# Rework of the final FFN down-projection stage: buffering depth, unit size, loop structure and division of work between engines

A Trainium2 kernel in raw Bass, reviewed for correctness before it was run.

## The reference

~~~python
import numpy as np
import jax
import jax.numpy as jnp
def _softmax(x, axis=-1):
    return jax.nn.softmax(x, axis=axis)
def _gelu(x):
    return jax.nn.gelu(x, approximate=True)
def _silu(x):
    return jax.nn.silu(x)
def _sigmoid(x):
    return jax.nn.sigmoid(x)
def _layernorm(x, axis=-1, eps=1e-05):
    m = jnp.mean(x, axis=axis, keepdims=True)
    v = jnp.var(x, axis=axis, keepdims=True)
    return (x - m) / jnp.sqrt(v + eps)
def _scatter_add(tgt, idx, src, axis=0):
    return tgt.at[idx].add(src)
def _segment_sum(src, seg, n):
    return jax.ops.segment_sum(src, seg, n)
kernel_name = 'mk_audio_tower_d1_tok_audfeat1024_r4_3d906a'
def setup_inputs(seed: int=0):
    np.random.seed(seed)
    _w = jnp.asarray
    def _rec_inputs():
        import jax
        import jax.numpy as jnp
        _rk = jax.random.key(seed)
        x = -0.000125008 + 0.999885 * jax.random.normal(jax.random.fold_in(_rk, 1), (32, 750, 256), jnp.float32)
        return x
    x = _rec_inputs()
    def _L0_tok_setup():
        import jax, jax.numpy as jnp
        from jax import lax
        import numpy as np
        B, L, D, J = (8, 1024, 256, 6)
        K = 2 * J
        PAD = (K - 2) // 2
        EPS = 1e-05
        def _conv1d(x, W, b):
            y = lax.conv_general_dilated(x, W, window_strides=(2,), padding=((PAD, PAD),), dimension_numbers=('NCH', 'OIH', 'NCH'))
            return y + b[None, :, None]
        key = jax.random.key(seed)
        ks = jax.random.split(key, 6)
        fan = 1.0 / np.sqrt(D * K)
        h = jax.random.normal(ks[0], (B, L, D), dtype=jnp.float32)
        W1 = jax.random.uniform(ks[1], (D, D, K), jnp.float32, -fan, fan)
        b1 = jax.random.uniform(ks[2], (D,), jnp.float32, -fan, fan)
        W2 = jax.random.uniform(ks[3], (D, D, K), jnp.float32, -fan, fan)
        b2 = jax.random.uniform(ks[4], (D,), jnp.float32, -fan, fan)
        gamma = jnp.ones((D,), jnp.float32)
        beta = jnp.zeros((D,), jnp.float32)
        adpfactor = jnp.float32(1.0)
        return {'h': h, 'W1': W1, 'b1': b1, 'W2': W2, 'b2': b2, 'gamma': gamma, 'beta': beta, 'adpfactor': adpfactor}
    _L0_tok_all = _L0_tok_setup()
    _L0_tok_in = {k: v for k, v in _L0_tok_all.items() if k in ('W1', 'b1', 'W2', 'b2', 'gamma', 'beta', 'adpfactor')}
    del _L0_tok_all
    def _L0_attn_setup():
        import jax, jax.numpy as jnp
        import numpy as np
        FEATS = 256
        HEAD = 16
        HEAD_DIM = FEATS // HEAD
        EPS = 1e-12
        def _l2norm(t):
            n = jnp.sqrt(jnp.sum(t * t, axis=-1, keepdims=True))
            return t / jnp.maximum(n, EPS)
        key = jax.random.key(seed)
        ks = jax.random.split(key, 10)
        s = 0.02
        inp = {'x': jax.random.normal(ks[0], (4, 512, FEATS), dtype=jnp.float32), 'Wq': jax.random.normal(ks[1], (FEATS, FEATS), dtype=jnp.float32) * s, 'bq': jnp.zeros((FEATS,), dtype=jnp.float32), 'Wk': jax.random.normal(ks[2], (FEATS, FEATS), dtype=jnp.float32) * s, 'bk': jnp.zeros((FEATS,), dtype=jnp.float32), 'Wv': jax.random.normal(ks[3], (FEATS, FEATS), dtype=jnp.float32) * s, 'bv': jnp.zeros((FEATS,), dtype=jnp.float32), 'Wo': jax.random.normal(ks[4], (FEATS, FEATS), dtype=jnp.float32) * s, 'bo': jnp.zeros((FEATS,), dtype=jnp.float32), 'm': jnp.full((HEAD,), 0.5, dtype=jnp.float32)}
        return inp
    _L0_attn_all = _L0_attn_setup()
    _L0_attn_in = {k: v for k, v in _L0_attn_all.items() if k in ('Wq', 'bq', 'Wk', 'bk', 'Wv', 'bv', 'Wo', 'bo', 'm')}
    del _L0_attn_all
    def _L0_ffn_setup():
        import jax, jax.numpy as jnp
        import numpy as np
        BLOCK = 32
        W_BITS = 4
        ACT_BITS = 16
        def act_qdq(x):
            qmax = 2.0 ** (ACT_BITS - 1) - 1.0
            scale = jnp.maximum(jnp.max(jnp.abs(x)) / qmax, 1e-12)
            return jnp.clip(jnp.round(x / scale), -qmax - 1.0, qmax) * scale
        def fixed_qdq_u16(x):
            scale = 1.0 / 65536.0
            return jnp.clip(jnp.round(x / scale), 0.0, 65535.0) * scale
        def lpbq_dequant(w):
            O, I = w.shape
            qmax = 2.0 ** (W_BITS - 1) - 1.0
            wb = w.reshape(O, I // BLOCK, BLOCK)
            s = jnp.maximum(jnp.max(jnp.abs(wb), axis=-1, keepdims=True) / qmax, 1e-12)
            wq = jnp.clip(jnp.round(wb / s), -qmax - 1.0, qmax) * s
            return wq.reshape(O, I)
        key = jax.random.key(seed)
        k1, k2, k3, k4 = jax.random.split(key, 4)
        B, S, H, I = (2, 1024, 256, 768)
        x = jax.random.normal(k1, (B, S, H), jnp.float32)
        w_gate = jax.random.normal(k2, (I, H), jnp.float32) * 0.02
        w_up = jax.random.normal(k3, (I, H), jnp.float32) * 0.02
        w_down = jax.random.normal(k4, (H, I), jnp.float32) * 0.02
        return {'x': x, 'w_gate': w_gate, 'w_up': w_up, 'w_down': w_down}
    _L0_ffn_all = _L0_ffn_setup()
    _L0_ffn_in = {k: v for k, v in _L0_ffn_all.items() if k in ('w_gate', 'w_up', 'w_down')}
    del _L0_ffn_all
    return {'x': x, 'L0_tok_W1': _L0_tok_in['W1'], 'L0_tok_b1': _L0_tok_in['b1'], 'L0_tok_W2': _L0_tok_in['W2'], 'L0_tok_b2': _L0_tok_in['b2'], 'L0_tok_gamma': _L0_tok_in['gamma'], 'L0_tok_beta': _L0_tok_in['beta'], 'L0_tok_adpfactor': _L0_tok_in['adpfactor'], 'L0_attn_Wq': _L0_attn_in['Wq'], 'L0_attn_bq': _L0_attn_in['bq'], 'L0_attn_Wk': _L0_attn_in['Wk'], 'L0_attn_bk': _L0_attn_in['bk'], 'L0_attn_Wv': _L0_attn_in['Wv'], 'L0_attn_bv': _L0_attn_in['bv'], 'L0_attn_Wo': _L0_attn_in['Wo'], 'L0_attn_bo': _L0_attn_in['bo'], 'L0_attn_m': _L0_attn_in['m'], 'L0_ffn_w_gate': _L0_ffn_in['w_gate'], 'L0_ffn_w_up': _L0_ffn_in['w_up'], 'L0_ffn_w_down': _L0_ffn_in['w_down']}
def reference(x, L0_tok_W1, L0_tok_b1, L0_tok_W2, L0_tok_b2, L0_tok_gamma, L0_tok_beta, L0_tok_adpfactor, L0_attn_Wq, L0_attn_bq, L0_attn_Wk, L0_attn_bk, L0_attn_Wv, L0_attn_bv, L0_attn_Wo, L0_attn_bo, L0_attn_m, L0_ffn_w_gate, L0_ffn_w_up, L0_ffn_w_down):
    import jax
    import jax.numpy as jnp
    def _L0_tok_ref(h, W1, b1, W2, b2, gamma, beta, adpfactor):
        import jax, jax.numpy as jnp
        from jax import lax
        import numpy as np
        B, L, D, J = (8, 1024, 256, 6)
        K = 2 * J
        PAD = (K - 2) // 2
        EPS = 1e-05
        def _conv1d(x, W, b):
            y = lax.conv_general_dilated(x, W, window_strides=(2,), padding=((PAD, PAD),), dimension_numbers=('NCH', 'OIH', 'NCH'))
            return y + b[None, :, None]
        x = jnp.transpose(h, (0, 2, 1))
        y1 = jnp.transpose(_conv1d(x, W1, b1), (0, 2, 1))
        y2 = jnp.transpose(_conv1d(x, W2, b2), (0, 2, 1))
        gate = jax.nn.sigmoid(adpfactor * y2)
        x_out = y1 * gate
        mu = jnp.mean(x_out, axis=-1, keepdims=True)
        var = jnp.var(x_out, axis=-1, keepdims=True)
        x_out = (x_out - mu) * lax.rsqrt(var + EPS) * gamma + beta
        return jax.nn.silu(x_out)
    def _L0_attn_ref(x, Wq, bq, Wk, bk, Wv, bv, Wo, bo, m):
        import jax, jax.numpy as jnp
        import numpy as np
        FEATS = 256
        HEAD = 16
        HEAD_DIM = FEATS // HEAD
        EPS = 1e-12
        def _l2norm(t):
            n = jnp.sqrt(jnp.sum(t * t, axis=-1, keepdims=True))
            return t / jnp.maximum(n, EPS)
        b, n, f = x.shape
        def proj(W, bias):
            y = x @ W + bias
            return y.reshape(b, n, HEAD, HEAD_DIM).transpose(0, 2, 1, 3)
        q = _l2norm(proj(Wq, bq))
        k = _l2norm(proj(Wk, bk))
        v = proj(Wv, bv)
        sim = jnp.einsum('bhid,bhjd->bhij', q, k)
        sigma_m = jax.nn.sigmoid(m).reshape(1, HEAD, 1, 1)
        scaling = jnp.asarray(n, dtype=x.dtype) ** sigma_m
        attn = sim / scaling
        out = jnp.einsum('bhij,bhjd->bhid', attn, v)
        out = out.transpose(0, 2, 1, 3).reshape(b, n, f)
        return out @ Wo + bo
    def _L0_ffn_ref(x, w_gate, w_up, w_down):
        import jax, jax.numpy as jnp
        import numpy as np
        BLOCK = 32
        W_BITS = 4
        ACT_BITS = 16
        def act_qdq(x):
            qmax = 2.0 ** (ACT_BITS - 1) - 1.0
            scale = jnp.maximum(jnp.max(jnp.abs(x)) / qmax, 1e-12)
            return jnp.clip(jnp.round(x / scale), -qmax - 1.0, qmax) * scale
        def fixed_qdq_u16(x):
            scale = 1.0 / 65536.0
            return jnp.clip(jnp.round(x / scale), 0.0, 65535.0) * scale
        def lpbq_dequant(w):
            O, I = w.shape
            qmax = 2.0 ** (W_BITS - 1) - 1.0
            wb = w.reshape(O, I // BLOCK, BLOCK)
            s = jnp.maximum(jnp.max(jnp.abs(wb), axis=-1, keepdims=True) / qmax, 1e-12)
            wq = jnp.clip(jnp.round(wb / s), -qmax - 1.0, qmax) * s
            return wq.reshape(O, I)
        x = act_qdq(x)
        up = act_qdq(x @ lpbq_dequant(w_up).T)
        gate = act_qdq(x @ lpbq_dequant(w_gate).T)
        sig = fixed_qdq_u16(jax.nn.sigmoid(gate))
        gate = act_qdq(gate * sig)
        o = act_qdq(gate * up)
        return o @ lpbq_dequant(w_down).T
    h = _L0_tok_ref(x, L0_tok_W1, L0_tok_b1, L0_tok_W2, L0_tok_b2, L0_tok_gamma, L0_tok_beta, L0_tok_adpfactor)
    h = h + _L0_attn_ref(_layernorm(h, axis=-1), L0_attn_Wq, L0_attn_bq, L0_attn_Wk, L0_attn_bk, L0_attn_Wv, L0_attn_bv, L0_attn_Wo, L0_attn_bo, L0_attn_m)
    h = h + _L0_ffn_ref(_layernorm(h, axis=-1), L0_ffn_w_gate, L0_ffn_w_up, L0_ffn_w_down)
    return h
_drawn_inputs = setup_inputs
def setup_inputs(seed=0):
    import zlib
    import numpy as np
    out = dict(_drawn_inputs(seed))
    spreads = {'L0_tok_gamma': (1.0, 0.2),
     'L0_tok_beta': (0.0, 0.1),
     'L0_attn_bq': (0.0, 0.536),
     'L0_attn_bk': (0.0, 0.1),
     'L0_attn_bv': (0.0, 0.1),
     'L0_attn_bo': (0.0, 0.1),
     'L0_attn_m': (0.5, 0.6)}
    factors = {'L0_tok_b1': 2.877, 'L0_tok_b2': 8.0}
    for name, (base, spread) in spreads.items():
        noise = np.random.default_rng([zlib.crc32(name.encode()), seed]).standard_normal(out[name].shape)
        drawn = base * np.exp(spread * noise) if base else spread * noise
        out[name] = jnp.asarray(drawn.astype(out[name].dtype))
    for name, factor in factors.items():
        out[name] = (out[name] * factor).astype(out[name].dtype)
    return out
~~~

## The kernel before

This version passed the check below.

Parts that the change does not touch are left out, as marked.

~~~python
import math
from contextlib import ExitStack
import concourse.bass as bass
from concourse import mybir
F32, F32R = mybir.dt.float32, mybir.dt.float32r
I16, U16, I32 = mybir.dt.int16, mybir.dt.uint16, mybir.dt.int32
ACT = mybir.ActivationFunctionType
ALU = mybir.AluOpType
RMAX = bass.bass_isa.ReduceOp.max
AXX = mybir.AxisListType.X
PASSES = ((0, 0), (0, 1), (1, 0))
B, L, D, KC = 32, 750, 256, 12
PAD = (KC - 2) // 2
N = (L + 2 * PAD - KC) // 2 + 1
CH = D // 128
J = KC // 2
TAPS = 3
GRP = J // TAPS
NW = 2 * CH * GRP
UT = 128
ROWS = 384
KINDS = 3
NPAIR = B // 2
NCT = NPAIR * KINDS
XL = 2 * UT + J
SL = UT + 2
OFF = (PAD + 1) // 2, PAD // 2
T, TOK = 3, N // 3
HEADS, HD = 16, 16
LN_EPS = 1e-5
STREAMS = ((0, 2, ALU.subtract, SL), (1, 3, ALU.subtract, SL - 1), (1, 2, ALU.add, UT),
           (2, 1, ALU.subtract, UT), (4, 5, ALU.add, UT), (5, 4, ALU.subtract, UT))
NS = len(STREAMS)
USES = ((0, 0), (2, 0), (3, 0), (1, 0)), ((1, 1), (4, 0), (5, 0), (0, 2))
NI = 768
BLK = 32
NTOK = B * N
FT = 500
NFT = NTOK // FT
DT = FT // 2
HT = NI // 128
MT = 2 * HT
QMAX = 32767.0
# ... lines 44 to 50 left out
def conv_tower(nc, a, dram):
    ctx = ExitStack()
    def sb(name, shape, dt=F32):
        return ctx.enter_context(nc.sbuf_tensor(name, shape, dt))
    def sem(name):
        return ctx.enter_context(nc.semaphore(name))
    RING = 3
    with ctx:
# ... lines 59 to 73 left out
        bank = [ctx.enter_context(nc.psum_tensor(f"conv_bank{i}", [128, 512], F32)) for i in range(8)]
# ... lines 75 to 110 left out
        N_PIECES = [len(list(x_pieces(0, kind))) for kind in range(KINDS)]
# ... lines 112 to 293 left out
        def _(pe):
            def conv(s, k):
                m = bank[4 * (k % 2):4 * (k % 2) + 4]
                wait(pe, out_sum, 5 * (s - 1))
                for c in range(CH):
                    pe.wait_ge(s_lo, CH * s + c + 1)
                    for w in range(2 * GRP * c, 2 * GRP * (c + 1)):
# ... lines 301 to 303 left out
                        for f, (st, shift) in enumerate(USES[grp]):
                            for i, (a_, b_) in enumerate(PASSES):
                                mm = pe.matmul(m[f][:], s_part[a_][ring(k, c)][:, ph, st, shift:shift + UT],
                                               conv_w[b_][:, w, f], start=(w == 0 and i == 0),
                                               stop=(w == NW - 1 and i == 2))
                    mm.then_inc(half_done, 1)
            for s in range(2 * KINDS):
                conv(s, s)
# ... lines 312 to 314 left out
def attention(nc, a, dram, x_max):
    ctx = ExitStack()
    def sb(name, shape, dt=F32):
        return ctx.enter_context(nc.sbuf_tensor(name, shape, dt))
    def sem(name):
        return ctx.enter_context(nc.semaphore(name))
    with ctx:
# ... lines 322 to 346 left out
        bank = [ctx.enter_context(nc.psum_tensor(f"att_bank{i}", [128, 512], F32)) for i in range(8)]
        XNT, QT = bank[0:2], bank[0:2]
        QK = bank[2], bank[4], bank[5]
        V01, V2, MWO, HEADM = bank[3], bank[6], bank[7], bank[5]
        XN3T = bank[2], bank[4]
        ATT = bank[3], bank[6]
# ... lines 353 to 367 left out
        N_CONSTS = 8
        def steps(run, eng, last=4):
            for s in range(6):
                run(s, s % 2, lambda k, s=s: s >= k)
# ... lines 372 to 374 left out
            for s in range(B, B + last):
                run(s, s % 2, lambda k, s=s: s - k < B)
        def stored(par, count):
            return 8 * (count - par)
        block = ctx.enter_context(nc.Block())
        @block.sync
        def _(sp):
            rows = dram["hx"].rearrange("s p e k d -> (s p e) k d").rearrange("(b n) k d -> b n k d", n=ROWS)
            def load(dst, n, k, sem_):
                sp.dma_start(dst, rows[bass.ds(n, 1), 0:N, k].rearrange("b (t p) d -> p (b t) d", p=TOK)
                             ).then_inc(sem_, 16)
            def run(s, par, has):
                if has(0):
                    wait_alone(sp, xnT_done, 2 * (s - 1), sp_seen)
                    load(xn[:, par], s, 1, xn_in[par])
                if has(2):
                    wait_alone(sp, h2_ready, 2 * (s - 3), sp_seen)
                    load(h_bo[:, par], s - 2, 0, h_in[par])
                if has(4):
                    m = s - 4
                    wait_alone(sp, h2_ready, 2 * m + 2, sp_seen)
                    sp.dma_start(dram["h2"][bass.ds(m, 1)].rearrange("b t p d -> p (b t) d"), h2[:, par]
                                 ).then_inc(h2_stored[par], 16)
                if has(5):
                    m, mp = s - 5, 1 - par
                    wait_alone(sp, xn3T_ready, 2 * m + 2, sp_seen)
                    sp.dma_start(dram["xn3T"][:, :, bass.ds(m * N, N)], xn3T[:, mp]).then_inc(xn3T_stored[mp], 16)
            steps(run, sp, 5)
            for par in range(2):
# ... lines 404 to 406 left out
        def _(act):
# ... lines 408 to 415 left out
            act.activation(m_exp[:], m_rep[:], ACT.Sigmoid).then_inc(m_steps, 1)
            act.activation(qkv_w[0][:], qkv_w_raw[:], ACT.Copy).then_inc(qkv_w_hi, 1)
            def run(s, par, has):
                if has(0):
                    wait(act, v_done, 3 * (s - 1))
                    for c in range(CH):
                        act.wait_ge(xnT_done, 2 * s + c + 1)
                        act.activation(xnT[0][par][:, c], XNT[c][:, 0:N], ACT.Copy).then_inc(xnT_hi, 1)
                if has(4):
                    m = s - 4
# ... lines 426 to 436 left out
                if has(3):
                    m = s - 3
                    act.wait_ge(mwo_done, m + 1)
                    wait(act, att_done, 2 * m)
                    act.activation(m_wo[:].rearrange("p c d -> p (c d)"), MWO[:], ACT.Copy).then_inc(mwo_ready, 1)
                if has(4):
                    m = s - 4
                    wait(act, xn3T_stored[par], stored(par, m))
                    wait(act, x_amax_ready, m - 1)
                    for c in range(CH):
                        act.wait_ge(xn3T_done, 2 * m + c + 1)
                        act.activation(xn3T[:, par, c], XN3T[c][:, 0:N], ACT.Copy).then_inc(xn3T_ready, 1)
                if has(1):
                    n = s - 1
                    act.wait_ge(norm2_ready, 4 * n + 4)
                    act.activation(nr[:], norm2[:], ACT.Sqrt).then_inc(root_ready, 1)
                if has(2):
                    n = s - 2
                    wait(act, att_done, 2 * (n - 1))
                    for c in range(CH):
                        act.wait_ge(qT_done, 2 * n + c + 1)
                        act.activation(qT[:, par, c], QT[c][:, 0:N], ACT.Copy).then_inc(qT_ready, 1)
            steps(run, act)
        @block.gpsimd
        def _(pool):
            for tile, value in ((ident, 0.0), (block_ones, 1.0), (neg_half, -0.5), (eps, LN_EPS), (n_base, float(N))):
                pool.memset(tile[:], value).then_inc(set_, 1)
            pool.wait_ge(set_, 5)
            pool.affine_select(out=ident[:], in_=ident[:], compare_op=ALU.not_equal, fill=1.0, base=0,
# ... lines 466 to 472 left out
            pool.wait_ge(m_steps, 1)
            pool.tensor_scalar(m_exp[:], m_exp[:], -1.0, None, ALU.mult).then_inc(m_steps, 1)
            pool.wait_ge(m_steps, 2)
            pool.tensor_tensor(inv_scaling[:], n_base[:], m_exp[:], ALU.pow).then_inc(m_steps, 1)
            pool.wait_ge(m_steps, 3)
            pool.wait_ge(built, 3)
            for c in range(CH):
                pool.tensor_scalar(head_mask[:, c], block_ones[:], inv_scaling[:, c:c + 1], None, ALU.mult
                                   ).then_inc(m_steps, 1)
            def run(s, par, has):
                if has(1):
                    n, np_ = s - 1, 1 - par
# ... lines 485 to 488 left out
                if has(3):
                    m, mp = s - 3, 1 - par
                    pool.wait_ge(mv_ready, 3 * m + 3)
                    pool.tensor_tensor(var_eps[:], mv[:, :, 1], eps[0:TOK], ALU.add).then_inc(veps_ready, 1)
                    pool.wait_ge(veps_ready, m + 1)
                    wait(pool, xn3_ready, 3 * (m - 1))
# ... lines 495 to 500 left out
        def _(dve):
            dve.wait_ge(qkv_w_hi, 1)
            dve.tensor_tensor(qkv_w[1][:], qkv_w_raw[:], qkv_w[0][:].bitcast(F32), ALU.subtract).then_inc(qkv_w_lo, 1)
            dve.wait_ge(consts_in, 16 * N_CONSTS)
            dve.wait_ge(m_steps, 5)
            def run(s, par, has):
                if has(0):
                    for c in range(CH):
                        dve.wait_ge(xnT_hi, 2 * s + c + 1)
                        dve.tensor_tensor(xnT[1][par][:, c], XNT[c][:, 0:N], xnT[0][par][:, c].bitcast(F32),
                                          ALU.subtract).then_inc(xnT_lo, 1)
                if has(4):
                    dve.wait_ge(rstd_ready, s - 3)
                    dve.scalar_tensor_tensor(shift[:, par], mv[:, :, 0], -1.0, rstd[:, par], ALU.mult, ALU.mult
                                             ).then_inc(shift_ready, 1)
                if has(1):
# ... lines 517 to 540 left out
                    dve.wait_ge(newton, 3 * n + 1)
                    dve.tensor_tensor(nr[:], inv, inv, ALU.mult).then_inc(newton, 1)
                    dve.wait_ge(newton, 3 * n + 2)
                    dve.scalar_tensor_tensor(nr[:], nr[:], -0.5, norm2[:], ALU.mult, ALU.mult).then_inc(newton, 1)
                    dve.wait_ge(newton, 3 * n + 3)
                    dve.scalar_tensor_tensor(inv, nr[:], 1.5, inv, ALU.add, ALU.mult).then_inc(inv_ready, 1)
                if has(4):
                    m = s - 4
                    dve.wait_ge(xn3T_ready, 2 * m + 2)
                    dve.tensor_reduce(x_amax[:, bass.ds(m, 1)], xn3T[:, par].rearrange("p c n -> p (c n)"), AXX, ALU.max,
                                      apply_absolute_value=True).then_inc(x_amax_ready, 1)
                if has(2):
                    n = s - 2
                    wait(dve, mwo_done, n - 1)
                    dve.wait_ge(headm_done, n + 1)
                    dve.tensor_tensor(head_m[:, par].rearrange("p c q -> p (c q)"), HEADM[:, 0:D],
                                      head_mask[:].rearrange("p c q -> p (c q)"), ALU.mult).then_inc(headm_ready, 1)
                if has(3):
                    m, mp = s - 3, 1 - par
                    wait(dve, h2_stored[mp], stored(mp, m))
                    wait(dve, xn3_ready, 3 * (m - 1))
                    dve.wait_ge(h_in[mp], stored(mp, m) + 16)
                    dve.wait_ge(att_done, 2 * m + 2)
                    dve.tensor_tensor(h2[:, mp, 0:2], ATT[0][0:TOK].rearrange("p (t d) -> p t d", t=2),
                                      h_bo[:, mp, 0:2], ALU.add).then_inc(h2_ready, 1)
                    dve.tensor_tensor(h2[:, mp, 2], ATT[1][0:TOK, 0:D], h_bo[:, mp, 2], ALU.add).then_inc(h2_ready, 1)
                    dve.wait_ge(h2_ready, 2 * m + 2)
                    for t in range(T):
                        dve.bn_stats(stats[:, t], h2[:, mp, t]).then_inc(stats_ready, 1)
                    wait_alone(dve, stats_ready, 3 * m + 3, dve_seen)
                    for t in range(T):
# ... lines 572 to 576 left out
        def _(pe):
# ... lines 578 to 583 left out
            def qkv(n, par):
                pe.wait_ge(xnT_lo, 2 * n + 2)
                wait(pe, xn3T_ready, 2 * (n - 3))
                wait(pe, headm_ready, n - 1)
                def product(dst, t, lo, hi, done):
                    for c in range(CH):
                        for i, (a_, b_) in enumerate(PASSES):
                            mm = pe.matmul(dst, xnT[a_][par][:, c, t * TOK:(t + 1) * TOK], qkv_w[b_][:, c, lo:hi],
                                           start=(c == 0 and i == 0), stop=(c == CH - 1 and i == 2))
                    mm.then_inc(done, 1)
                for t in range(T):
                    product(QK[t][0:TOK], t, 0, 2 * D, qk_done)
# ... lines 596 to 600 left out
            pe.wait_ge(qkv_w_lo, 1)
            def run(s, par, has):
                if has(0):
                    pe.wait_ge(xn_in[par], stored(par, s) + 16)
                    wait(pe, qT_ready, 2 * (s - 2))
                    if not has(3):
# ... lines 607 to 613 left out
                if has(3):
# ... lines 615 to 617 left out
                    for c in range(CH):
                        mm = pe.matmul(MWO[:, c * D:(c + 1) * D], head_m[:, mp, c], wo[:, c], start=True, stop=True)
                    mm.then_inc(mwo_done, 1)
                if has(4):
                    m = s - 4
# ... lines 623 to 626 left out
                if has(2):
# ... lines 628 to 635 left out
                    for c in range(CH):
                        f = slice(c * 128, (c + 1) * 128)
                        for t in range(T):
                            mm = pe.matmul(HEADM[:, f], v[:, par, t, f], qk[:, par, t, D + c * 128:D + (c + 1) * 128],
                                           start=(t == 0), stop=(t == T - 1))
                    mm.then_inc(headm_done, 1)
                if has(3):
                    m, mp = s - 3, 1 - par
# ... lines 644 to 647 left out
                    for t in range(T):
# ... lines 649 to 652 left out
                        if t:
                            mm.then_inc(att_done, 1)
            steps(run, pe)
class Chain:
    def __init__(self, eng, sem):
        self.eng, self.sem, self.n = eng, sem, 0
    def step(self, ins):
        self.n += 1
        ins.then_inc(self.sem, 1)
        self.eng.wait_ge(self.sem, self.n)
def all_reduce_max(nc, name, parts):
    with ExitStack() as ctx:
        row = [ctx.enter_context(nc.sbuf_tensor(f"{name}_row{i}", [128, 1], F32)) for i in range(len(parts))]
        row_max, all_max = (ctx.enter_context(nc.semaphore(f"{name}_{x}")) for x in ("row_max", "all_max"))
        block = ctx.enter_context(nc.Block())
        @block.vector
        def _(dve):
            for i, (_out, tile) in enumerate(parts):
                dve.tensor_reduce(row[i][:], tile, AXX, ALU.max).then_inc(row_max, 1)
        @block.gpsimd
        def _(pool):
# ... lines 674 to 677 left out
def ffn_weights(nc, a, gu_w, down_w):
# ... lines 679 to 681 left out
    with ExitStack() as ctx:
        def sb(name, shape, dt=F32):
            return ctx.enter_context(nc.sbuf_tensor(name, shape, dt))
        def sem(name):
            return ctx.enter_context(nc.semaphore(name))
# ... lines 687 to 691 left out
        bank = [ctx.enter_context(nc.psum_tensor(f"w_bank{i}", [128, 512], F32)) for i in range(4)]
# ... lines 693 to 742 left out
        def _(act):
            for g, (i, put, tiles) in enumerate(groups):
                act.wait_ge(w_turned, g + 1)
                for n, (k, r) in enumerate(tiles):
                    act.activation(put(0, k, r), bank[g % 4][:, n * 128:(n + 1) * 128], ACT.Copy).then_inc(w_hi, 1)
def gate_up_products(pe, banks, gu_w, x_part, par, tile_no, taken, ready, done):
    ready()
    for mt in range(MT):
# ... lines 751 to 753 left out
        for c in range(CH):
            for i, (a_, b_) in enumerate(PASSES):
                mm = pe.matmul(banks[use % len(banks)][:, 0:FT], gu_w[a_][:, c, mt * 128:(mt + 1) * 128],
                               x_part[b_][:, par, c], start=(c == 0 and i == 0), stop=(c == CH - 1 and i == 2))
        mm.then_inc(done, 1)
def ffn_max(nc, dram, gu_w, x_int, x_max, sx, g_max, u_max):
    with ExitStack() as ctx:
        def sb(name, shape, dt=F32):
            return ctx.enter_context(nc.sbuf_tensor(name, shape, dt))
        def sem(name):
            return ctx.enter_context(nc.semaphore(name))
# ... lines 765 to 767 left out
        bank = [ctx.enter_context(nc.psum_tensor(f"max_bank{i}", [128, 512], F32)) for i in range(8)]
# ... lines 769 to 773 left out
        def _(sp):
            def load(n, par):
                wait_alone(sp, int_ready, n - 1, sp_seen)
                sp.dma_start(x_rows[:, par], dram["xn3T"][:, :, bass.ds(n * FT, FT)]).then_inc(x_in[par], 16)
            load(0, 0)
            load(1, 1)
# ... lines 780 to 783 left out
        def _(act):
            act.wait_ge(scales, 2)
            def quantise(n, par):
                act.wait_ge(x_in[par], 8 * (n - par) + 16)
                act.activation(x_int[:, :, bass.ds(n * FT, FT)], x_rows[:, par], ACT.Copy, scale=inv_x[:, 0:1]
# ... lines 789 to 793 left out
        def _(dve):
            dve.tensor_scalar(sx[:], x_max[:], 1.0 / QMAX, 1e-12, ALU.mult, ALU.max).then_inc(scales, 1)
            dve.wait_ge(scales, 1)
            dve.reciprocal(inv_x[:], sx[:]).then_inc(scales, 1)
# ... lines 798 to 801 left out
            def maxima(n, par):
                for mt in range(MT):
                    dve.wait_ge(gu_done, MT * n + mt + 1)
                    out, col = (g_max, mt) if mt < MT // 2 else (u_max, mt - MT // 2)
                    dve.tensor_reduce(out[:, bass.ds(n * (MT // 2) + col, 1)], bank[(par * MT + mt) % 8][:, 0:FT],
                                      AXX, ALU.max, apply_absolute_value=True).then_inc(gu_taken, 1)
            split(0, 0)
            with dve.Fori(0, NFT - 3, 2) as n:
# ... lines 810 to 817 left out
        def _(pe):
# ... lines 819 to 823 left out
            with pe.Fori(2, NFT - 1, 2) as n:
                for par in range(2):
                    products(n + par, par)
def split_ints(eng, x_part, x_int, n, par, part_hi, part_ready):
    ints = x_int[:, :, bass.ds(n * FT, FT)]
    eng.tensor_copy(x_part[0][:, par], ints).then_inc(part_hi, 1)
    eng.wait_ge(part_hi, n + 1)
    eng.tensor_tensor(x_part[1][:, par], ints, x_part[0][:, par].bitcast(F32), ALU.subtract).then_inc(part_ready, 1)
def ffn_gate_up(nc, dram, gu_w, x_int, sx, g_top, u_top, s_g, s_u, p_max):
    with ExitStack() as ctx:
        def sb(name, shape, dt=F32):
            return ctx.enter_context(nc.sbuf_tensor(name, shape, dt))
        def sem(name):
            return ctx.enter_context(nc.semaphore(name))
# ... lines 838 to 844 left out
        bank = [ctx.enter_context(nc.psum_tensor(f"gu_bank{i}", [128, 512], F32)) for i in range(8)]
# ... lines 846 to 850 left out
        N_SCALES = 8
# ... lines 852 to 854 left out
        def _(sp):
            with sp.Fori(0, NFT - 1, 2) as i:
                for par in range(2):
                    n = i + par
                    wait_alone(sp, gu_taken, MT * n + MT, sp_seen)
                    sp.dma_start(dram["ui"][bass.ds(n, 1)].rearrange("b q m t -> q (b m) t"), ui[:, par]
                                 ).then_inc(ui_stored[par], 16)
                    wait_alone(sp, p_ready, n + 1, sp_seen)
                    sp.dma_start(dram["p"][bass.ds(n, 1)].rearrange("b q m t -> q (b m) t"), p[:, par]
                                 ).then_inc(p_stored[par], 16)
# ... lines 865 to 868 left out
        def _(act):
            act.wait_ge(scales, N_SCALES)
            def tile(n, par):
                wait(act, p_ready, n - 1)
                for mt in range(MT):
                    act.wait_ge(gu_done, MT * n + mt + 1)
                    if mt == HT:
                        wait(act, si_ready, n)
                        act.wait_ge(gu_taken, MT * n + HT)
                        act.activation(sig[:], gi[:, par], ACT.Sigmoid, scale=s_g[:, 0:1]).then_inc(sig_ready, 1)
                        wait(act, ui_stored[par], 8 * (n - par))
                    dst, f = (gi[:, par, mt], f_g) if mt < HT else (ui[:, par, mt - HT], f_u)
# ... lines 881 to 888 left out
        def _(dve):
# ... lines 890 to 895 left out
            def split(n, par):
                wait(dve, gu_done, MT * (n - 1))
                split_ints(dve, x_part, x_int, n, par, part_hi, part_ready)
            def tile(n, par):
                dve.wait_ge(sig_ready, n + 1)
                dve.tensor_scalar(si[:], sig[:], 65536.0, 65535.0, ALU.mult, ALU.min).then_inc(si_ready, 1)
                dve.wait_ge(si_ready, n + 1)
                wait(dve, p_stored[par], 8 * (n - par))
                dve.tensor_tensor(p[:, par], gi[:, par], si[:], ALU.mult).then_inc(p_ready, 1)
                dve.wait_ge(p_ready, n + 1)
                dve.tensor_reduce(p_max[:, bass.ds(n, 1)], p[:, par].rearrange("q m t -> q (m t)"), AXX, ALU.max,
                                  apply_absolute_value=True).then_inc(p_max_ready, 1)
            split(0, 0)
            split(1, 1)
# ... lines 910 to 930 left out
def ffn_product_max(nc, dram, gs, p_top, s_g, s_3, o_max):
    with ExitStack() as ctx:
        def sb(name, shape, dt=F32):
            return ctx.enter_context(nc.sbuf_tensor(name, shape, dt))
        def sem(name):
            return ctx.enter_context(nc.semaphore(name))
# ... lines 937 to 944 left out
        def _(sp):
            def load(n, par):
                wait_alone(sp, gs_ready, n - 1, sp_seen)
                sp.dma_start(p[:, par], dram["p"][bass.ds(n, 1)].rearrange("b q m t -> q (b m) t")).then_inc(p_in[par], 16)
                wait_alone(sp, o_ready, 2 * (n - 1), sp_seen)
                sp.dma_start(ui[:, par], dram["ui"][bass.ds(n, 1)].rearrange("b q m t -> q (b m) t")).then_inc(ui_in[par], 16)
            load(0, 0)
            load(1, 1)
            with sp.Fori(2, NFT - 1, 2) as n:
                for par in range(2):
                    load(n + par, par)
        @block.scalar
        def _(act):
            act.wait_ge(scales, 5)
            with act.Fori(0, NFT - 1, 2) as i:
                for par in range(2):
                    n = i + par
                    act.wait_ge(p_in[par], 8 * i + 16)
                    act.activation(gs[:, bass.ds(n, 1)].rearrange("q b m t -> q (b m) t"), p[:, par], ACT.Copy,
                                   scale=f_3[:, 0:1]).then_inc(gs_ready, 1)
        @block.vector
        def _(dve):
            chain = Chain(dve, scales)
            chain.step(dve.tensor_scalar(tmp[:], p_top[:], s_g[:, 0:1], 1.0 / 65536.0, ALU.mult, ALU.mult))
            chain.step(dve.tensor_scalar(s_3[:], tmp[:], 1.0 / QMAX, 1e-12, ALU.mult, ALU.max))
            chain.step(dve.reciprocal(tmp[:], s_3[:]))
            chain.step(dve.tensor_scalar(f_3[:], tmp[:], s_g[:, 0:1], 1.0 / 65536.0, ALU.mult, ALU.mult))
            chain.step(dve.tensor_copy(tmp[:], f_3[:]))
            def tile(n, par):
                dve.wait_ge(gs_ready, n + 1)
                dve.wait_ge(ui_in[par], 8 * (n - par) + 16)
                for half in range(2):
                    m = slice(half * HT // 2, (half + 1) * HT // 2)
                    wait(dve, o_max_ready, 2 * n + half - 1)
                    dve.tensor_tensor(o[:, m], gs[:, bass.ds(n, 1), m].rearrange("q b m t -> q (b m) t"),
                                      ui[:, par, m], ALU.mult).then_inc(o_ready, 1)
                for half in range(2):
                    m = slice(half * HT // 2, (half + 1) * HT // 2)
                    dve.wait_ge(o_ready, 2 * n + half + 1)
                    dve.tensor_reduce(o_max[:, bass.ds(2 * n + half, 1)], o[:, m].rearrange("q m t -> q (m t)"),
                                      AXX, ALU.max, apply_absolute_value=True).then_inc(o_max_ready, 1)
            tile(0, 0)
            tile(1, 1)
            with dve.Fori(2, NFT - 1, 2) as n:
                for par in range(2):
                    tile(n + par, par)
            dve.wait_ge(o_max_ready, 2 * NFT)
def ffn_down(nc, dram, down_w, gs, o_top, s_3, s_u, out):
    with ExitStack() as ctx:
        def sb(name, shape, dt=F32):
            return ctx.enter_context(nc.sbuf_tensor(name, shape, dt))
        def sem(name):
            return ctx.enter_context(nc.semaphore(name))
        tmp, s_4, f_4 = sb("o_tmp", [128, 1]), sb("s_4", [128, 1]), sb("f_4", [128, 1])
        ui, oi = sb("ui_down", [128, 2, HT, DT], I16), sb("oi", [128, 2, HT, DT], I16)
        o_part = [sb(f"o_part{i}", [128, 2, HT, DT], F32R) for i in range(2)]
        h2 = sb("h2_rows", [TOK, 2, 2, D])
        ffn = sb("ffn", [TOK, 2, 2, D])
        res = sb("res", [TOK, 2, 2, D])
        bank = [ctx.enter_context(nc.psum_tensor(f"down_bank{i}", [128, 512], F32)) for i in range(2)]
        scales, oi_ready, hi_ready, lo_ready = sem("o_scales"), sem("oi_ready"), sem("o_hi_ready"), sem("o_lo_ready")
        down_done, ffn_ready, res_ready = sem("down_done"), sem("ffn_ready"), sem("res_ready")
        ui_in, h2_in = [sem(f"uid_in{i}") for i in range(2)], [sem(f"h2_in{i}") for i in range(2)]
        stored = [sem(f"stored{i}") for i in range(2)]
        h2_rows = dram["h2"].rearrange("b t p d -> (b t) p d")
        out_rows = out.rearrange("(g p) d -> g p d", p=TOK)
        sp_seen = sem("sp_seen")
        block = ctx.enter_context(nc.Block())
        @block.sync
        def _(sp):
            def load(n, half):
                k = 2 * n + half
                wait_alone(sp, oi_ready, k - 1, sp_seen)
                sp.dma_start(ui[:, half], dram["ui"][bass.ds(n, 1), :, :, half * DT:(half + 1) * DT].rearrange(
                    "b q m t -> q (b m) t")).then_inc(ui_in[half], 16)
                wait_alone(sp, res_ready, k - 1, sp_seen)
                sp.dma_start(h2[:, half], h2_rows[bass.ds(2 * k, 2)].rearrange("g p d -> p g d")).then_inc(h2_in[half], 16)
            load(0, 0)
            load(0, 1)
            with sp.Fori(1, NFT) as n:
                for half in range(2):
                    load(n, half)
        @block.gpsimd
        def _(pool):
            def tile(n, half):
                k = 2 * n + half
                pool.wait_ge(ffn_ready, k + 1)
                pool.wait_ge(h2_in[half], 16 * n + 16)
                wait(pool, stored[half], 16 * n)
                pool.tensor_tensor(res[:, half], ffn[:, half], h2[:, half], ALU.add).then_inc(res_ready, 1)
            tile(0, 0)
            tile(0, 1)
            with pool.Fori(1, NFT) as n:
                for half in range(2):
                    tile(n, half)
        @block.scalar
        def _(act):
            act.wait_ge(scales, 6)
            def hi(k, half):
                act.wait_ge(oi_ready, k + 1)
                wait(act, down_done, k - 1)
                act.activation(o_part[0][:, half], oi[:, half], ACT.Copy).then_inc(hi_ready, 1)
            def take(k, half):
                act.wait_ge(down_done, k + 1)
                wait(act, res_ready, k - 1)
                act.activation(ffn[:, half].rearrange("p g d -> p (g d)"), bank[half][0:TOK], ACT.Copy,
                               scale=s_4[0:TOK, 0:1]).then_inc(ffn_ready, 1)
            def store(k, half):
                act.wait_ge(res_ready, k + 1)
                act.dma_start(out_rows[bass.ds(2 * k, 2)].rearrange("g p d -> p g d"), res[:, half]).then_inc(stored[half], 16)
            hi(0, 0)
            hi(1, 1)
            take(0, 0)
            hi(2, 0)
            take(1, 1)
            store(0, 0)
            hi(3, 1)
            with act.Fori(2, 2 * NFT - 3, 2) as i:
                for half in range(2):
                    take(i + half, half)
                    store(i + half - 1, 1 - half)
                    hi(i + half + 2, half)
            take(2 * NFT - 2, 0)
            store(2 * NFT - 3, 1)
            take(2 * NFT - 1, 1)
            store(2 * NFT - 2, 0)
            store(2 * NFT - 1, 1)
            for half in range(2):
                act.wait_ge(stored[half], 16 * NFT)
        @block.vector
        def _(dve):
            chain = Chain(dve, scales)
            chain.step(dve.tensor_scalar(tmp[:], o_top[:], s_3[:, 0:1], s_u[:, 0:1], ALU.mult, ALU.mult))
            chain.step(dve.tensor_scalar(s_4[:], tmp[:], 1.0 / QMAX, 1e-12, ALU.mult, ALU.max))
            chain.step(dve.reciprocal(tmp[:], s_4[:]))
            chain.step(dve.tensor_scalar(f_4[:], tmp[:], s_3[:, 0:1], s_u[:, 0:1], ALU.mult, ALU.mult))
            chain.step(dve.tensor_copy(tmp[:], f_4[:]))
            chain.step(dve.tensor_copy(tmp[:], s_4[:]))
            def quantise(n, half):
                k = 2 * n + half
                dve.wait_ge(ui_in[half], 16 * n + 16)
                wait(dve, lo_ready, k - 1)
                dve.scalar_tensor_tensor(oi[:, half], gs[:, bass.ds(n, 1), :, half * DT:(half + 1) * DT].rearrange(
                    "q b m t -> q (b m) t"), f_4[:, 0:1], ui[:, half], ALU.mult, ALU.mult).then_inc(oi_ready, 1)
            def lo(n, half):
                k = 2 * n + half
                dve.wait_ge(hi_ready, k + 1)
                dve.tensor_tensor(o_part[1][:, half], oi[:, half], o_part[0][:, half].bitcast(F32), ALU.subtract
                                  ).then_inc(lo_ready, 1)
            quantise(0, 0)
            with dve.Fori(0, NFT - 1) as n:
                quantise(n, 1)
                lo(n, 0)
                quantise(n + 1, 0)
                lo(n, 1)
            quantise(NFT - 1, 1)
            lo(NFT - 1, 0)
            lo(NFT - 1, 1)
        @block.tensor
        def _(pe):
            def tile(k, half):
                pe.wait_ge(lo_ready, k + 1)
                wait(pe, ffn_ready, k - 1)
                for g in range(2):
                    tok = slice(g * TOK, (g + 1) * TOK)
                    for c in range(HT):
                        for i, (a_, b_) in enumerate(PASSES):
                            mm = pe.matmul(bank[half][0:TOK, g * D:(g + 1) * D], o_part[a_][:, half, c, tok],
                                           down_w[b_][:, c], start=(c == 0 and i == 0), stop=(c == HT - 1 and i == 2))
                mm.then_inc(down_done, 1)
            tile(0, 0)
            tile(1, 1)
            with pe.Fori(2, 2 * NFT - 1, 2) as k:
                for half in range(2):
                    tile(k + half, half)
def build(nc, a, out):
    with ExitStack() as ctx:
        def scalar(name):
            return ctx.enter_context(nc.sbuf_tensor(name, [128, 1], F32))
        x_max, sx, g_top, u_top, s_g, s_u, p_top, s_3, o_top = (
            scalar(x) for x in ("x_max", "sx", "g_top", "u_top", "s_g", "s_u", "p_top", "s_3", "o_top"))
        dram = {"hx": nc.dram_tensor("hx_dram", (NCT, 128, 2, 2, D), F32, kind="Internal").ap(),
                "h2": nc.dram_tensor("h2_dram", (B, T, TOK, D), F32, kind="Internal").ap(),
                "xn3T": nc.dram_tensor("xn3T_dram", (128, CH, NTOK), F32, kind="Internal").ap(),
                "ui": nc.dram_tensor("ui_dram", (NFT, 128, HT, FT), I16, kind="Internal").ap(),
                "p": nc.dram_tensor("p_dram", (NFT, 128, HT, FT), F32, kind="Internal").ap()}
        conv_tower(nc, a, dram)
        attention(nc, a, dram, x_max)
        with ExitStack() as c1:
            def sb(name, shape, dt=F32):
                return c1.enter_context(nc.sbuf_tensor(name, shape, dt))
            down_w = [sb(f"down_w{p}", [128, NI // 128, D], F32R) for p in range(2)]
            p_max, o_max = sb("p_max", [128, NFT]), sb("o_max", [128, 2 * NFT])
            with ExitStack() as c2:
                gu_w = [c2.enter_context(nc.sbuf_tensor(f"gu_w{p}", [128, CH, 2 * NI], F32R)) for p in range(2)]
                x_int = c2.enter_context(nc.sbuf_tensor("x_int", [128, CH, NTOK], I16))
                g_max = c2.enter_context(nc.sbuf_tensor("g_max", [128, NFT * HT], F32))
                u_max = c2.enter_context(nc.sbuf_tensor("u_max", [128, NFT * HT], F32))
                ffn_weights(nc, a, gu_w, down_w)
                ffn_max(nc, dram, gu_w, x_int, x_max, sx, g_max, u_max)
                all_reduce_max(nc, "gu", ((g_top, g_max[:]), (u_top, u_max[:])))
                ffn_gate_up(nc, dram, gu_w, x_int, sx, g_top, u_top, s_g, s_u, p_max)
            all_reduce_max(nc, "pm", ((p_top, p_max[:]),))
            gs = c1.enter_context(nc.sbuf_tensor("gs", [128, NFT, HT, FT], I16))
            ffn_product_max(nc, dram, gs, p_top, s_g, s_3, o_max)
            all_reduce_max(nc, "om", ((o_top, o_max[:]),))
            ffn_down(nc, dram, down_w, gs, o_top, s_3, s_u, out)
def kernel(x, L0_tok_W1, L0_tok_b1, L0_tok_W2, L0_tok_b2, L0_tok_gamma, L0_tok_beta, L0_tok_adpfactor,
           L0_attn_Wq, L0_attn_bq, L0_attn_Wk, L0_attn_bk, L0_attn_Wv, L0_attn_bv, L0_attn_Wo, L0_attn_bo,
           L0_attn_m, L0_ffn_w_gate, L0_ffn_w_up, L0_ffn_w_down):
    import numpy as np
    import concourse.bacc as bacc
    from concourse.bass_utils import run_bass_kernel_spmd
    def conv_rows(w):
        w = np.asarray(w).reshape(D, CH, 128, GRP, TAPS, 2)
        return np.ascontiguousarray(w.transpose(2, 1, 5, 3, 4, 0).reshape(128, NW, TAPS, D))
    def chunk_rows(w):
        return np.ascontiguousarray(np.asarray(w).reshape(CH, 128, D).transpose(1, 0, 2))
    xT = np.ascontiguousarray(np.asarray(x).reshape(B, N, 2, CH, 128)[:, :, ::-1].transpose(4, 0, 3, 2, 1))
    arrays = {
# ... lines 1165 to 1174 left out
    a = {k: nc.dram_tensor(f"in_{k}", v.shape, mybir.dt.from_np(v.dtype), kind="ExternalInput").ap()
         for k, v in arrays.items()}
    out = nc.dram_tensor("out", (NTOK, D), F32, kind="ExternalOutput").ap()
# ... lines 1178 to 1181 left out
~~~

## The change

The down projection is re-cut from 250-token halves into 96 units of 125 tokens, with rings of four slots for the quantised activations, their high and low parts and the PSUM banks. ScalarE scales each PSUM result straight into the output tile and GpSimd adds the residual in place, so the separate `ffn` buffer goes away. The output stores move from the ScalarE queue to the sync queue, where residual loads are issued two pairs ahead. The deeper rings should let quantisation, splitting, matmul and evacuation overlap further.

~~~diff
--- before.py
+++ after.py
@@ -989,89 +989,100 @@
                 for par in range(2):
                     tile(n + par, par)
             dve.wait_ge(o_max_ready, 2 * NFT)
 def ffn_down(nc, dram, down_w, gs, o_top, s_3, s_u, out):
+    RING = 4
+    NU = 4 * NFT
+    STEP = 2 * RING
     with ExitStack() as ctx:
         def sb(name, shape, dt=F32):
             return ctx.enter_context(nc.sbuf_tensor(name, shape, dt))
         def sem(name):
             return ctx.enter_context(nc.semaphore(name))
         tmp, s_4, f_4 = sb("o_tmp", [128, 1]), sb("s_4", [128, 1]), sb("f_4", [128, 1])
-        ui, oi = sb("ui_down", [128, 2, HT, DT], I16), sb("oi", [128, 2, HT, DT], I16)
-        o_part = [sb(f"o_part{i}", [128, 2, HT, DT], F32R) for i in range(2)]
+        ui, oi = sb("ui_down", [128, RING, HT, DT], I16), sb("oi", [128, RING, HT, TOK], I16)
+        o_part = [sb(f"o_part{i}", [128, RING, HT, TOK], F32R) for i in range(2)]
         h2 = sb("h2_rows", [TOK, 2, 2, D])
-        ffn = sb("ffn", [TOK, 2, 2, D])
-        res = sb("res", [TOK, 2, 2, D])
-        bank = [ctx.enter_context(nc.psum_tensor(f"down_bank{i}", [128, 512], F32)) for i in range(2)]
+        res = sb("res", [TOK, RING, 2, D])
+        bank = [ctx.enter_context(nc.psum_tensor(f"down_bank{i}", [128, 512], F32)) for i in range(RING)]
         scales, oi_ready, hi_ready, lo_ready = sem("o_scales"), sem("oi_ready"), sem("o_hi_ready"), sem("o_lo_ready")
         down_done, ffn_ready, res_ready = sem("down_done"), sem("ffn_ready"), sem("res_ready")
-        ui_in, h2_in = [sem(f"uid_in{i}") for i in range(2)], [sem(f"h2_in{i}") for i in range(2)]
-        stored = [sem(f"stored{i}") for i in range(2)]
+        ui_in, h2_in = [sem(f"uid_in{i}") for i in range(RING)], [sem(f"h2_in{i}") for i in range(2)]
+        stored = [sem(f"stored{i}") for i in range(RING)]
         h2_rows = dram["h2"].rearrange("b t p d -> (b t) p d")
         out_rows = out.rearrange("(g p) d -> g p d", p=TOK)
         sp_seen = sem("sp_seen")
         block = ctx.enter_context(nc.Block())
+        def steps(eng, run, ahead=0):
+            for j in range(STEP):
+                run(0, j)
+            with eng.Fori(1, NU // STEP - 1) as q:
+                for j in range(STEP):
+                    run(q, j)
+            for j in range(STEP - ahead):
+                run(NU // STEP - 1, j)
         @block.sync
         def _(sp):
-            def load(n, half):
-                k = 2 * n + half
-                wait_alone(sp, oi_ready, k - 1, sp_seen)
-                sp.dma_start(ui[:, half], dram["ui"][bass.ds(n, 1), :, :, half * DT:(half + 1) * DT].rearrange(
-                    "b q m t -> q (b m) t")).then_inc(ui_in[half], 16)
-                wait_alone(sp, res_ready, k - 1, sp_seen)
-                sp.dma_start(h2[:, half], h2_rows[bass.ds(2 * k, 2)].rearrange("g p d -> p g d")).then_inc(h2_in[half], 16)
-            load(0, 0)
-            load(0, 1)
-            with sp.Fori(1, NFT) as n:
-                for half in range(2):
-                    load(n, half)
+            def load_ui(q, j):
+                k, half = RING * q + j, j % 2
+                wait_alone(sp, oi_ready, 2 * (k - RING + 1), sp_seen)
+                sp.dma_start(ui[:, j], dram["ui"][bass.ds(RING // 2 * q + j // 2, 1), :, :, half * DT:(half + 1) * DT
+                                                  ].rearrange("b q m t -> q (b m) t")).then_inc(ui_in[j], 16)
+            def load_h2(k, par):
+                sp.dma_start(h2[:, par], h2_rows[bass.ds(2 * k, 2)].rearrange("g p d -> p g d")).then_inc(h2_in[par], 16)
+            def store(k, j, loads):
+                wait_alone(sp, res_ready, 2 * (k + 1), sp_seen)
+                if loads:
+                    load_h2(k + 2, j % 2)
+                sp.dma_start(out_rows[bass.ds(2 * k, 2)].rearrange("g p d -> p g d"), res[:, j]).then_inc(stored[j], 16)
+            for j in range(RING - 1):
+                load_ui(0, j)
+            for k in range(2):
+                load_h2(k, k)
+            for j in range(RING):
+                load_ui((j + RING - 1) // RING, (j + RING - 1) % RING)
+                store(j, j, True)
+            with sp.Fori(1, NFT * 2 // RING - 1) as q:
+                for j in range(RING):
+                    load_ui(q + (j + RING - 1) // RING, (j + RING - 1) % RING)
+                    store(RING * q + j, j, True)
+            load_ui(NFT * 2 // RING - 1, RING - 1)
+            for j in range(RING):
+                store(NFT * 2 - RING + j, j, j < RING - 2)
+            for j in range(RING):
+                sp.wait_ge(stored[j], 16 * (NFT * 2 // RING))
         @block.gpsimd
         def _(pool):
-            def tile(n, half):
-                k = 2 * n + half
-                pool.wait_ge(ffn_ready, k + 1)
-                pool.wait_ge(h2_in[half], 16 * n + 16)
-                wait(pool, stored[half], 16 * n)
-                pool.tensor_tensor(res[:, half], ffn[:, half], h2[:, half], ALU.add).then_inc(res_ready, 1)
-            tile(0, 0)
-            tile(0, 1)
-            with pool.Fori(1, NFT) as n:
-                for half in range(2):
-                    tile(n, half)
+            def add(q, j):
+                k = j // 2
+                pool.wait_ge(ffn_ready, STEP * q + j + 1)
+                if j % 2 == 0:
+                    pool.wait_ge(h2_in[k % 2], 16 * (RING // 2 * q + k // 2 + 1))
+                pool.tensor_tensor(res[:, k, j % 2], res[:, k, j % 2], h2[:, k % 2, j % 2], ALU.add).then_inc(res_ready, 1)
+            steps(pool, add)
         @block.scalar
         def _(act):
             act.wait_ge(scales, 6)
-            def hi(k, half):
-                act.wait_ge(oi_ready, k + 1)
-                wait(act, down_done, k - 1)
-                act.activation(o_part[0][:, half], oi[:, half], ACT.Copy).then_inc(hi_ready, 1)
-            def take(k, half):
-                act.wait_ge(down_done, k + 1)
-                wait(act, res_ready, k - 1)
-                act.activation(ffn[:, half].rearrange("p g d -> p (g d)"), bank[half][0:TOK], ACT.Copy,
-                               scale=s_4[0:TOK, 0:1]).then_inc(ffn_ready, 1)
-            def store(k, half):
-                act.wait_ge(res_ready, k + 1)
-                act.dma_start(out_rows[bass.ds(2 * k, 2)].rearrange("g p d -> p g d"), res[:, half]).then_inc(stored[half], 16)
-            hi(0, 0)
-            hi(1, 1)
-            take(0, 0)
-            hi(2, 0)
-            take(1, 1)
-            store(0, 0)
-            hi(3, 1)
-            with act.Fori(2, 2 * NFT - 3, 2) as i:
-                for half in range(2):
-                    take(i + half, half)
-                    store(i + half - 1, 1 - half)
-                    hi(i + half + 2, half)
-            take(2 * NFT - 2, 0)
-            store(2 * NFT - 3, 1)
-            take(2 * NFT - 1, 1)
-            store(2 * NFT - 2, 0)
-            store(2 * NFT - 1, 1)
-            for half in range(2):
-                act.wait_ge(stored[half], 16 * NFT)
+            def hi(q, j):
+                u = STEP * q + j
+                act.wait_ge(oi_ready, u + 1)
+                wait(act, down_done, u - RING + 1)
+                act.activation(o_part[0][:, j % RING], oi[:, j % RING], ACT.Copy).then_inc(hi_ready, 1)
+            def take(q, j):
+                act.wait_ge(down_done, STEP * q + j + 1)
+                if j % 2 == 0:
+                    wait(act, stored[j // 2], 16 * q)
+                act.activation(res[:, j // 2, j % 2], bank[j % RING][0:TOK, 0:D], ACT.Copy, scale=s_4[0:TOK, 0:1]
+                               ).then_inc(ffn_ready, 1)
+            AHEAD = RING - 1
+            def run(q, j):
+                hi(q + (j + AHEAD) // STEP, (j + AHEAD) % STEP)
+                take(q, j)
+            for j in range(AHEAD):
+                hi(0, j)
+            steps(act, run, AHEAD)
+            for j in range(STEP - AHEAD, STEP):
+                take(NU // STEP - 1, j)
         @block.vector
         def _(dve):
             chain = Chain(dve, scales)
             chain.step(dve.tensor_scalar(tmp[:], o_top[:], s_3[:, 0:1], s_u[:, 0:1], ALU.mult, ALU.mult))
@@ -1079,45 +1090,39 @@
             chain.step(dve.reciprocal(tmp[:], s_4[:]))
             chain.step(dve.tensor_scalar(f_4[:], tmp[:], s_3[:, 0:1], s_u[:, 0:1], ALU.mult, ALU.mult))
             chain.step(dve.tensor_copy(tmp[:], f_4[:]))
             chain.step(dve.tensor_copy(tmp[:], s_4[:]))
-            def quantise(n, half):
-                k = 2 * n + half
-                dve.wait_ge(ui_in[half], 16 * n + 16)
-                wait(dve, lo_ready, k - 1)
-                dve.scalar_tensor_tensor(oi[:, half], gs[:, bass.ds(n, 1), :, half * DT:(half + 1) * DT].rearrange(
-                    "q b m t -> q (b m) t"), f_4[:, 0:1], ui[:, half], ALU.mult, ALU.mult).then_inc(oi_ready, 1)
-            def lo(n, half):
-                k = 2 * n + half
-                dve.wait_ge(hi_ready, k + 1)
-                dve.tensor_tensor(o_part[1][:, half], oi[:, half], o_part[0][:, half].bitcast(F32), ALU.subtract
-                                  ).then_inc(lo_ready, 1)
+            def quantise(q, j):
+                u = STEP * q + j
+                if j % 2 == 0:
+                    dve.wait_ge(ui_in[j // 2], 16 * (q + 1))
+                wait(dve, lo_ready, u - RING + 1)
+                tok = slice(j % 4 * TOK, (j % 4 + 1) * TOK)
+                dve.scalar_tensor_tensor(oi[:, j % RING], gs[:, bass.ds(2 * q + j // 4, 1), :, tok].rearrange(
+                    "q b m t -> q (b m) t"), f_4[:, 0:1], ui[:, j // 2, :, j % 2 * TOK:(j % 2 + 1) * TOK],
+                    ALU.mult, ALU.mult).then_inc(oi_ready, 1)
+            def lo(q, j):
+                dve.wait_ge(hi_ready, STEP * q + j + 1)
+                dve.tensor_tensor(o_part[1][:, j % RING], oi[:, j % RING], o_part[0][:, j % RING].bitcast(F32),
+                                  ALU.subtract).then_inc(lo_ready, 1)
+            def run(q, j):
+                quantise(q + (j + 1) // STEP, (j + 1) % STEP)
+                lo(q, j)
             quantise(0, 0)
-            with dve.Fori(0, NFT - 1) as n:
-                quantise(n, 1)
-                lo(n, 0)
-                quantise(n + 1, 0)
-                lo(n, 1)
-            quantise(NFT - 1, 1)
-            lo(NFT - 1, 0)
-            lo(NFT - 1, 1)
+            steps(dve, run, 1)
+            lo(NU // STEP - 1, STEP - 1)
         @block.tensor
         def _(pe):
-            def tile(k, half):
-                pe.wait_ge(lo_ready, k + 1)
-                wait(pe, ffn_ready, k - 1)
-                for g in range(2):
-                    tok = slice(g * TOK, (g + 1) * TOK)
-                    for c in range(HT):
-                        for i, (a_, b_) in enumerate(PASSES):
-                            mm = pe.matmul(bank[half][0:TOK, g * D:(g + 1) * D], o_part[a_][:, half, c, tok],
-                                           down_w[b_][:, c], start=(c == 0 and i == 0), stop=(c == HT - 1 and i == 2))
+            def unit(q, j):
+                u = STEP * q + j
+                pe.wait_ge(lo_ready, u + 1)
+                wait(pe, ffn_ready, u - RING + 1)
+                for c in range(HT):
+                    for i, (a_, b_) in enumerate(PASSES):
+                        mm = pe.matmul(bank[j % RING][0:TOK, 0:D], o_part[a_][:, j % RING, c],
+                                       down_w[b_][:, c], start=(c == 0 and i == 0), stop=(c == HT - 1 and i == 2))
                 mm.then_inc(down_done, 1)
-            tile(0, 0)
-            tile(1, 1)
-            with pe.Fori(2, 2 * NFT - 1, 2) as k:
-                for half in range(2):
-                    tile(k + half, half)
+            steps(pe, unit)
 def build(nc, a, out):
     with ExitStack() as ctx:
         def scalar(name):
             return ctx.enter_context(nc.sbuf_tensor(name, [128, 1], F32))
~~~

## The check

The check is the build for the chip, then a run in the instruction-level simulator with its race detector on. The run must end, and the outputs must be finite and agree with the reference within bounds. The ways it can end:

A. it passes
B. a data race: two accesses to the same memory (SBUF, PSUM or DRAM) that nothing orders, a PSUM bank conflict among them
C. a semaphore race: a wait that different increments can meet, or an increment or clear that is not ordered with a wait and can change what the wait sees
D. deadlock or hang: instructions wait on each other for ever, whether the build finds the cycle, the simulator stops, or the run times out
E. NaN or inf turns up in an output or on the way
F. wrong values: finite, but they differ from the reference by more than the check allows
G. a read of memory that was never written or still holds another tile's data, or an access out of bounds
H. the build refuses the kernel: no space, an operand or instruction that the hardware rules do not allow, or a check of the builder such as low-precision accumulation
I. the chip stops the program with an error

## The review, before the run

Constants: TOK = 125, NFT = 24, HT = 6, DT = 250, so NU = 96, STEP = 8 and there are 12 rounds. A pair k = u//2 covers 250 tokens, with k from 0 to 47.

**Trip counts.** `steps` runs round 0, then `Fori(1, 11)`, then round 11.
- DVE: one leading `quantise(0, 0)`, then `steps(dve, run, 1)`, then a last `lo(11, 7)`. That is 96 of each.
- ScalarE: `hi` 0–2 first, last `hi` at `(11, 7)` from j = 4, then `take` 5–7. That is 96 of each.
- SP: `load_ui` covers k = 0..47, ending with `load_ui(11, 3)`. Stores cover 0..47. `load_h2` stops at 47 through `j < RING - 2`.
- Each `stored[j]` reaches 16·12, the value of the final wait.

**`oi` ring.** `quantise(u)` waits `lo_ready >= u-3`, so `lo(u-4)` is done. That `lo` had waited for `hi(u-4)`, so both readers are finished.

**`o_part`.** `hi(u)` waits `down_done >= u-3`, so `unit(u-4)` has read both parts. `lo(u)` inherits this through `hi_ready`. `unit(u-4)` itself followed `lo(u-4)`, the other reader of part 0.

**PSUM.** The bank is u % 4. `unit(u)` waits `ffn_ready >= u-3`, after `take(u-4)`. Each bank holds one accumulation group with its own start, and `take` reads only the written `[0:TOK, 0:D]`.

**`ui`.** `load_ui` of pair k waits `oi_ready >= 2(k-3)`, which is exactly when both units of pair k-4 are consumed. Even units wait `ui_in[j // 2] >= 16(q+1)`. Odd units rely on the preceding wait on the same engine, as `ffn_product_max` already does with its two halves.

**`h2`.** There are two slots. `store(k)` waits `res_ready >= 2(k+1)` and only then issues `load_h2(k + 2, ...)` into the same parity. `add` waits 16(2q + k//2 + 1) with slot k in 0..3, which is the right occurrence: pair 4q+k is load number 2q + k//2 of its parity.

**`res`.** `take` on even j waits `stored[j//2] >= 16q`, so the store of pair k-4 has landed. Pool follows `ffn_ready`, and the store follows both adds. No DMA semaphore has two transfers in flight: each new load or store is gated on a consumer that waited for the previous one.

**Deadlock.** The tightest chain is `take(2k+1)`, which follows `hi(2k+4)` and so needs `ui` pair k+2. SP issues that load before `store(k-1)`. `lo(2k+1)` follows `quantise(2k+2)`, which needs pair k+1, issued earlier still. `take` of pair k needs `store(k-4)`. Ahead of that store SP has only `load_ui(k-1)`, gated on `oi_ready >= 2(k-4)`, and that is already met. No cycle appears.

**Indices.** `gs` tile 2q + j//4 peaks at 23, and the slice `j % 4 * TOK` matches the unit. The `ui` DRAM tile is `RING // 2 * q + j // 2` with half j % 2, equal to k//2 and k%2. Output and h2 groups 2k and 2k+1 stay below 96. Int16 rows now start at multiples of 250 bytes, which satisfies element alignment. The 125-column float32r stationary operand is the same as before.

**Numerics.** The three passes, the scale and the residual add are unchanged.

**Least trusted: SBUF space.** Bytes per partition:
- `gs` 144000, `down_w` 12288, the max rows 288
- `ui` 12000, `oi` 6000, `o_part` 24000
- `h2` 4096, `res` 8192

The sum is 210864, plus twelve small scalars and padding, so about 211300. The Trainium skill's page on SBUF gives about 208 KiB usable on trn2, or 212992. The old stage needed about 205000. It fits with under 2 KiB spare, and 128-byte rounding of every tensor would still give about 212600. PSUM uses four of eight banks.

The second doubt is the helper `wait`/`wait_alone` with negative integers. The old code already passed −1 and 0, so they must be skipped.

Chances: A 86%, B 3%, C 2%, D 2%, E 0.5%, F 1.5%, G 1%, H 3.5%, I 0.5%.

Forecast: A

## The result

The version passed the check.

## Which parts matter

Each of these was run through the same check:

- the change without its part at lines 1083 to 1119 (from `def quantise(n, half):`) of the kernel before: was refused by the build ("AssertionError: scalar_tensor_tensor free size mismatch: AP[0] has 750 elements per partition, AP[1] has 1500 elements per partition /   line 1162, in build: ffn_down(nc, dram, down_w, gs, o_top, s_3, s_u, out) /   line 1085, in ffn_down: @block.vector")

## Why

The result shows that the build accepted the version, the run ended, the race detector stayed silent and the values agreed. Which line earns which part of that comes from reading; only one partial version was run.

**Order of loads and stores on SP.** This is the place nearest a deadlock.
- On ScalarE, `run` issues `hi` three units ahead of `take`, so `take` of unit 2k+1 stands behind `hi` of unit 2k+4. That `hi` waits for `quantise` of unit 2k+4, which waits for `ui` pair k+2.
- On SP, pair j+3 is loaded before `store` of pair j, so pair k+2 is issued before the store of pair k-1.
- The load itself waits for `oi_ready` at 2(k-1), which needs only pairs up to k-2.
- Had SP issued pair k+2 behind the store of pair k, the cycle would close. That store waits for `res_ready` of pair k, which needs `take` of unit 2k+1, which stands behind `hi` of unit 2k+4, which needs the load (not run).

**`res`.** It now has three users.
- `take` writes it, Pool adds into it, and SP stores it.
- `wait(act, stored[j // 2], 16 * q)` asks for exactly the q earlier stores of that slot. Odd units are covered by the even unit just before them on the same engine.
- A threshold of `16 * (q + 1)` would wait for the store of data not yet made (not run).

**`h2`.** Two slots serve a ring of four output slots.
- `store` waits for `res_ready` at 2(k+1), so both adds of pair k have read the slot. Only then does it call `load_h2(k + 2, j % 2)`.
- Pool waits for 16·(2q + k//2 + 1). Pair 4q+k is the load with that ordinal on its parity, so the count is exact.

**The four-slot unit rings.** Each reuse waits for unit u-4.
- `quantise` waits for `lo_ready` at u-3. The `lo` it covers had waited for `hi`, so both readers of `oi` are done.
- `hi` waits for `down_done` at u-3, which frees both parts.
- `unit` waits for `ffn_ready` at u-3, which frees the bank.
- A threshold one lower would no longer name unit u-4, the slot's last user. The reuse would then rest on other order in the code: for `hi`, `take` of unit u-4 stands just before it on ScalarE and has itself waited for `down_done` at u-3 (not run).

**Counts.** `Fori` excludes its end, as the old `dve.Fori(0, NFT - 1)` followed by `quantise(NFT - 1, 1)` shows. So `steps` gives rounds 0, 1 to 10 and 11, which is 96 units with the lead-in and tail calls added. SP stores 48 pairs, 12 per slot, which matches the final wait of 16·12. The last `load_h2` is pair 47.

**Indices.** Unit 8q+j begins at token 125(8q+j). That is tile 2q + j//4 at offset (j % 4)·125, as `quantise` slices it. Agreement with the reference supports this.

**Space.** The review's sum of 210864 bytes per partition plus small tensors stays below the usable size. The build accepted it.

**The part left out.** With the old DVE and PE code, the build was refused in `@block.vector`: "AP[0] has 750 elements per partition, AP[1] has 1500 elements per partition". `oi` then held 6·125 elements per slot against 6·250 from `gs`. This shows that the new buffer shapes do not fit the old vector loops. It says nothing about the old PE loop, which the build did not reach, or about the waits, because that build never reached the simulator.

The evidence does not show how much slack any single wait has, nor how `wait` and `wait_alone` treat thresholds of zero or below, since their bodies are left out. For such thresholds the support is the passing runs of this version and of the kernel before, which already handed them values such as -1 and 0.

## On a chip

The check gives no speed on a chip, so whether the deeper rings pay off is open. By the Trainium skill's SBUF page, a VectorE instruction with two SBUF inputs contends with a GpSimd instruction that reads SBUF, and here `lo` and `quantise` run beside Pool's `add`. On correctness, the changed stage waits for a full multiple of 16 at each of its waits on a DMA semaphore, and nothing shown points to a divergence.

## The review in hindsight

The forecast was right. The deciding step was the deadlock chain: "SP issues that load before `store(k-1)`", set against `take` standing behind a `hi` three units ahead. It checked the new order of loads and stores on SP in terms of unit and pair numbers. The ring thresholds, trip counts and final `stored` value were also counted out and agree with the code.

The space estimate was sound as a bound: it summed the buffers and kept the forecast although little room was left. The negative thresholds were closed by the old code passing -1 and 0, which was a fair inference given that the helper bodies are left out. The review might have stated why `Fori` excludes its end, on which its trip counts rest; the old loops show it.

## What to carry to other kernels

When a stage is re-cut into smaller units with deeper rings, write every reuse threshold as "which earlier unit must be finished" and check it against each reader of the slot. When stores move to the queue that also issues loads, check that every load a consumer needs ahead of a store is issued before that store. Change the buffer shape and all the loops that index it together: here the build refused the old vector and tensor loops over the new buffers, for a size mismatch in the vector code. Add up the bytes per partition when rings grow, since the usable size can be nearly reached.
